# A change to a kernel

A Trainium2 kernel in raw Bass. Each change is traced through the code before it is run; then its result is given, and at the end why.

## The inputs

From the reference program:

~~~python
kernel_name = 'mk_audio_tower_d1_tok_audfeat512_r4_913191'
~~~

The reference program's inputs, by name, type and shape:

~~~text
x: float32 [16, 32, 750]
L0_tok_W_ve: float32 [128, 32]
L0_tok_b_ve: float32 [128]
L0_tok_W_lin: float32 [128, 128]
L0_tok_b_lin: float32 [128]
L0_attn_wq: float32 [128, 128]
L0_attn_bq: float32 [128]
L0_attn_wk: float32 [128, 128]
L0_attn_bk: float32 [128]
L0_attn_wv: float32 [128, 128]
L0_attn_bv: float32 [128]
L0_attn_wg: float32 [128, 128]
L0_attn_bg: float32 [128]
L0_ffn_Wr: float32 [128, 8]
L0_ffn_W1: float32 [8, 128, 512]
L0_ffn_b1: float32 [8, 512]
L0_ffn_W2: float32 [8, 512, 128]
L0_ffn_b2: float32 [8, 128]
~~~

## The kernel

This version passes the check below. Parts that the changes do not touch are left out, as marked.

~~~python
from contextlib import ExitStack
import numpy as np
import concourse.bass as bass
from concourse import mybir
F32 = mybir.dt.float32
BF16 = mybir.dt.bfloat16
I32 = mybir.dt.int32
U32 = mybir.dt.uint32
ALU = mybir.AluOpType
ACT = mybir.ActivationFunctionType
AX_X = mybir.AxisListType.X
B, CH, T, D = 16, 32, 750, 128
H, DH = 8, 16
C = 125
NC = T // C
HALF = NC // 2
N = B * T
E, F, CAP = 8, 512, 1024
FT = F // 128
G = CAP // 128
TILES = N // C
RUN = 4
# ... lines 23 to 25 left out
RSTD_AT = D + E + 1
# ... lines 27 to 35 left out
        self.no, self.pair, self.slot = no, pair, slot
def item(no):
    return Item(no, no // 2, no % 2)
def early(it, n):
    return it is not None and isinstance(it.no, int) and it.no < n
# ... lines 41 to 50 stand in the diff
POWER_AT = {PER_BLOCK * j - 3: j for j in range(1, BLOCKS)}
SPREAD_AT = {PER_BLOCK * j - 2: j for j in range(1, BLOCKS)}
def unit_order():
    order = [("n0", 0), ("n1", 0), ("w", 0), ("r0", 0), ("r1", 0)]
    for n in range(-1, B + 1):
        own, after, before = 0 <= n < B, n + 1 < B, n >= 1
        if after:
# ... lines 58 to 85 stand in the diff
    def laid(a, n):
        return np.zeros((128, n)) if a is None else a
    p = np.arange(128)
# ... lines 89 to 97 stand in the diff
        "lin_bias": laid(lin_bias, 1),
        "router": laid(router, E),
        "centre": np.eye(128) - 1.0 / 128,
        "same_item": (p[:, None] // CH == p[None, :] // CH),
        "eps": np.full((128, 1), EPS),
        "block_mean": (p[:, None] // CH == np.arange(BLOCKS)[None, :]) / 128.0,
# ... lines 104 to 118 stand in the diff
        "k_of": np.broadcast_to(np.arange(1, 4)[None, :], (128, 3)),
# ... lines 120 to 125 stand in the diff
            (np.arange(B)[None, :] * NC + np.arange(NC)[:, None]).reshape(-1)])[None, :],
            (128, (128 + G) * RUN + TILES)),
    }
    at = 0
# ... lines 130 to 134 left out
    return np.ascontiguousarray(np.concatenate(cols, axis=1))
def program(nc, x, w1, b1, w2, b2, consts, bias_row, out):
# ... lines 137 to 142 left out
    with ExitStack() as ctx:
# ... lines 144 to 147 left out
        def sem(name):
            return ctx.enter_context(nc.semaphore(name))
        cst = sb("cst", [128, consts.shape[1]])
        numbers16 = sb("numbers16", [128, (128 + G) * RUN + TILES], BF16)
        def const(name, rows=128):
            at, n = CONSTS[name]
            return cst[0:rows, at:at + n]
# ... lines 155 to 158 left out
        def s1(name, shape, dt=F32):
            return stage1.enter_context(nc.sbuf_tensor(name, shape, dt))
# ... lines 161 to 175 left out
        prod = s1("prod", [128, T])
        var_tok = s1("var_tok", [C, NC, PER_BLOCK])
        rstd_tok = s1("rstd_tok", [C, NC, PER_BLOCK])
        rstd_wide = s1("rstd_wide", [C, NC, PER_BLOCK, CH])
        s_norm = [s1(f"s_norm{k}", [128, T]) for k in range(2)]
# ... lines 181 to 196 stand in the diff
            return stage1.enter_context(nc.psum_tensor(name, shape, F32))
        bank = p1("bank", [128, BANKS, 512])
        ps_score = p1("ps_score", [128, 4, 512])
        embedding_in = sem("embedding_in")
        consts_in = sem("consts_in")
# ... lines 202 to 206 left out
        zeros_set = sem("zeros_set")
# ... lines 208 to 211 left out
        rstd1_done = sem("rstd1_done")
        rstd_spread = sem("rstd_spread")
        normed = sem("normed")
        e_loaded = [sem(f"e_loaded{k}") for k in range(PER_BLOCK)]
        r_loaded = [sem(f"r_loaded{k}") for k in range(PER_BLOCK)]
# ... lines 217 to 228 stand in the diff
        moments2_step = sem("moments2_step")
        rstd2_done = sem("rstd2_done")
        row_done = sem("row_done")
# ... lines 232 to 236 left out
        def chunk(c):
            return slice(c * C, (c + 1) * C)
        def half_of(k):
            return slice(k * HALF * C, (k + 1) * HALF * C)
        def bank_of(unit, no):
            return bank[:, AT[(unit, no)] % BANKS, :]
        def all_steps(step):
            for n in range(-1, B + 2):
                own = n if 0 <= n < B else None
                after = n + 1 if n + 1 < B else None
                before = n - 1 if 1 <= n <= B else None
                last = n - 2 if n >= 2 else None
                step(n, own, after, before, last)
        @block.sync
        def _(sp):
# ... lines 252 to 254 left out
            sp.dma_start(cst[:, FIRST:], consts[:, FIRST:]).then_inc(consts_in, 16)
            for at in (0, 64):
                sp.dma_start(w_raw[at + CH + 1:at + CH + 2, :, :].rearrange("p k d -> p (k d)"),
                             bias_row[:, :]).then_inc(consts_in, 16)
            def load(it):
                j, lo, slot = it // PER_BLOCK, it % PER_BLOCK * CH, it % PER_BLOCK
                mine = slice(lo, lo + CH)
                if it < PER_BLOCK:
                    sp.wait_ge(ones_set, 4 * PER_BLOCK)
                sp.wait_ge(smooth_done, j + 1)
                if j:
                    sp.wait_ge(filled["o1"], it - PER_BLOCK + 1)
                for at in (0, 64):
                    sp.dma_start(r_in[slot][at:at + CH, :], smooth[mine, j, :]).then_inc(r_loaded[slot], 16)
                sp.wait_ge(normed, 2 * j + 2)
                sp.wait_ge(read["r1"], j + 1)
                if j:
                    sp.wait_ge(filled["u2"], it - PER_BLOCK + 1)
# ... lines 273 to 278 left out
            def step(n, own, after, before, last):
# ... lines 280 to 286 left out
                if before is not None:
                    slot = before % 2
                    sp.wait_ge(read["o1"], before + 1)
# ... lines 290 to 293 left out
        def _(pe):
            pe.wait_ge(embedding_in, 16 * 2)
            pe.matmul(bank[:, 1, 0:CH + 1], const("lin_T"), const("ve"), start=True, stop=True)
            pe.matmul(bank[:, 2, 0:E], const("centre"), const("router"), start=True, stop=True).then_inc(setup_pe, 1)
            pe.wait_ge(setup_act, 1)
            pe.matmul(bank[:, 3, 0:CH + 1], const("centre"), we_d[:, :], start=True, stop=True).then_inc(setup_pe, 1)
            pe.wait_ge(setup_act, 2)
            centred = wec_d[:, 0:CH].unsqueeze(1).broadcast_to([D, PER_BLOCK, CH])
            for g in range(PER_BLOCK):
                rows = slice(g * CH, (g + 1) * CH)
                pe.matmul(bank[rows, 0, 0:128], wec_d[:, 0:CH], centred, start=True, stop=True, skip_group_check=True)
                pe.matmul(bank[rows, 0, 128:129], wec_d[:, 0:CH], wec_d[:, CH:CH + 1], start=True, stop=True,
                          skip_group_check=True)
# ... lines 307 to 311 left out
            def projection_weights():
                pe.wait_ge(consts_in, 16 * 3)
# ... lines 314 to 316 left out
            def keep_warm(n):
                for k in range(n):
                    pe.matmul(ps_score[:, 3, :], const("centre"), const("projections"), start=True, stop=True)
            def claim(unit, no):
                at = AT[(unit, no)]
                if at >= BANKS:
                    former, of = ORDER[at - BANKS]
                    if former[0] == "a":
                        pe.wait_ge(gated, batch_no(of, int(former[1])) + 1)
                    else:
                        pe.wait_ge(read[former], of + 1)
                return bank[:, at % BANKS, :]
# ... lines 329 to 376 stand in the diff
                    pe.wait_ge(setup_act, 3)
                    pe.wait_ge(squares_set, 1)
                pe.wait_ge(smooth_done, j + 1)
                for k in range(2):
                    ps = claim(f"n{k}", j)
                    pe.matmul(ps[:, 0:HALF * C], a_blk[:, :], smooth[:, j, half_of(k)], start=True,
                              stop=True).then_inc(filled[f"n{k}"], 1)
            def variance_unit(j):
                pe.wait_ge(read["n1"], j + 1)
                ps = claim("w", j)
# ... lines 387 to 389 left out
                m.then_inc(filled["w"], 1)
            def spread_units(j):
                pe.wait_ge(rstd_spread, j + 1)
                for k in range(2):
                    ps = claim(f"r{k}", j)
# ... lines 395 to 397 left out
                    m.then_inc(filled[f"r{k}"], 1)
            def feature_units(it, k):
                slot = it % PER_BLOCK
                if k == 0:
                    pe.wait_ge(e_loaded[slot], (it // PER_BLOCK + 1) * 64)
                for name, w, at in (("q", 0, 0), ("k", 1, 64)):
                    ps = claim(f"{name}{k}", it)
                    pe.matmul(ps[:, 0:HALF * C], w_raw[at:at + CH + 2, w, :], e_in[slot][at:at + CH + 2, half_of(k)],
                              start=True, stop=True).then_inc(filled[f"{name}{k}"], 1)
# ... lines 407 to 410 left out
            def token_units(it):
                ps = [claim(f"u{k}", it) for k in range(2)]
                for t in range(2):
                    for k, at in enumerate((0, 64)):
                        m = token_unit(it, ps[k], k, t, at)
                        if t:
                            m.then_inc(filled[f"u{k}"], 1)
            def last_tokens_and_gate(it):
                ps = claim("u2", it)
                for k in range(2):
                    m = token_unit(it, ps, 2, k, 0)
                    if k:
                        m.then_inc(filled["u2"], 1)
# ... lines 424 to 443 stand in the diff
                ps = [claim(f"o{k}", it) for k in range(2)]
                for c in range(HALF):
                    for k, at in enumerate((0, 64)):
# ... lines 447 to 456 stand in the diff
            projection_weights()
            variance_unit(0)
            keep_warm(8)
            spread_units(0)
            keep_warm(11)
            pe.wait_ge(setup_act, 4)
            def step(n, own, after, before, last):
                if own is not None:
                    scores(own, 1)
                if after is not None:
                    feature_units(after, 0)
# ... lines 468 to 491 stand in the diff
            act.dma_start(xin[:, 0, :], x_rows[0:128, :]).then_inc(x_in[0], 16)
            for j in range(1, BLOCKS):
                act.dma_start(xin[:, j, :], x_rows[j * 128:(j + 1) * 128, :]).then_inc(x_in[j], 16)
            act.wait_ge(setup_pe, 1)
            act.activation(we_d[:, 0:CH], bank[:, 1, 0:CH], ACT.Copy, scale=0.5 * ALPHA)
            act.activation(we_d[:, CH:CH + 1], bank[:, 1, CH:CH + 1], ACT.Identity, bias=const("lin_bias"))
            act.copy(o_rhs[:, D:D + E], bank[:, 2, 0:E]).then_inc(setup_act, 1)
            act.wait_ge(setup_pe, 2)
            act.copy(wec_d[:, :], bank[:, 3, 0:CH + 1]).then_inc(setup_act, 1)
# ... lines 501 to 503 left out
            act.activation(b_eps[:, :], bank[0:C, 2, 0:1], ACT.Identity, bias=const("eps", C),
                           scale=1.0 / D).then_inc(setup_act, 1)
            act.wait_ge(setup_pe, 4)
            act.copy(h_w[0:CH + 1, :], ps_score[0:CH + 1, 0, 0:D + E])
            act.copy(h_w[64:64 + CH + 1, :], ps_score[64:64 + CH + 1, 0, 0:D + E])
            act.wait_ge(setup_pe, 5)
            for at in (0, 64):
                i = act.copy(w_raw[at:at + CH + 1, :, :].rearrange("p k d -> p (k d)"), ps_score[at:at + CH + 1, 1, :])
# ... lines 512 to 527 stand in the diff
                    act.wait_ge(rows_out[it % 2], it // 2 * 16)
                act.wait_ge(filled[f"o{k}"], it + 1)
                act.copy(row_sb[it % 2][:, k * HALF:(k + 1) * HALF, 0:D + E],
                         bank_of(f"o{k}", it)[0:C, 0:HALF * (D + E)].rearrange("p (c d) -> p c d", d=D + E)
                         ).then_inc(read[f"o{k}"], 1)
            def gates(it):
                if it >= 2:
# ... lines 535 to 550 stand in the diff
            def keep_rstd(j):
                if j >= 2:
                    for k in range(PER_BLOCK):
                        act.wait_ge(e_loaded[k], (j - 1) * 64)
                for k in range(2):
                    act.wait_ge(normed, 2 * j + k + 1)
                    act.copy(rstd_rows[j % 2][:, half_of(k)], bank_of(f"r{k}", j)[:, 0:HALF * C]
                             ).then_inc(read[f"r{k}"], 1)
            def keep_logits(it):
                act.wait_ge(row_done, it + 1)
# ... lines 561 to 581 stand in the diff
            fills = 0
            for k in range(PER_BLOCK):
                for part in (e_in[k][CH:CH + 2, :], e_in[k][64 + CH:64 + CH + 2, :], r_in[k][CH:CH + 1, :],
                             r_in[k][64 + CH:64 + CH + 1, :]):
                    if fills:
                        pool.wait_ge(ones_set, fills)
# ... lines 588 to 616 stand in the diff
                    pool.wait_ge(rows_out[it % 2], it // 2 * 16)
                pool.tensor_tensor(row_sb[it % 2][:, :, RSTD_AT], moments2[:, :, 1], const("half", C)[:, 0:NC],
# ... lines 619 to 639 stand in the diff
            dve.memset(keep9[:, :], 1.0 - ALPHA)
            dve.memset(diff[:, 0:1], 0.0).then_inc(diff_done, 1)
            def smooth_diff(j):
# ... lines 643 to 645 left out
                dve.tensor_tensor(diff[:, 1:T], xin[:, j, 1:T], xin[:, j, 0:T - 1], ALU.subtract).then_inc(diff_done, 1)
            def smooth_forward(j):
                dve.wait_ge(diff_done, 2 * j + 2)
                dve.tensor_scalar(last_diff[:, :], diff[:, T - 1:T], 1.0 / ALPHA, None, ALU.mult).then_inc(diff_done, 1)
                if j:
                    dve.wait_ge(smooth_done, j)
                dve.tensor_tensor_scan(fwd[:, :], keep9[:, :], diff[:, :], 0.0, ALU.mult, ALU.add).then_inc(fwd_done, 1)
# ... lines 653 to 660 left out
            def norm_products(j):
                dve.wait_ge(setup_act, 3)
                if j:
                    dve.wait_ge(filled["w"], j)
                dve.wait_ge(smooth_done, j + 1)
                for k in range(2):
                    dve.wait_ge(filled[f"n{k}"], j + 1)
                    dve.scalar_tensor_tensor(prod[:, half_of(k)], bank_of(f"n{k}", j)[:, 0:HALF * C], a_twice[:, 0:1],
                                             smooth[:, j, half_of(k)], ALU.add, ALU.mult).then_inc(read[f"n{k}"], 1)
# ... lines 670 to 681 stand in the diff
                                rstd_tok[:, :, :].rearrange("p c b -> p (c b)").unsqueeze(2)
                                .broadcast_to([C, NC * PER_BLOCK, CH])).then_inc(rstd_spread, 1)
            def norm_rows(j):
                if j >= 2:
                    for k in range(PER_BLOCK):
                        dve.wait_ge(e_loaded[k], (j - 1) * 64)
                for k in range(2):
# ... lines 689 to 705 stand in the diff
                    dve.wait_ge(gate_done, it + 1)
# ... lines 707 to 735 stand in the diff
                                       products[:, :, :].rearrange("p v m -> p (v m)"), 0.0, ALU.mult,
# ... lines 737 to 744 stand in the diff
                                  bank_of(f"u{k}", it)[0:C, :].rearrange("p (t d) -> p t d", t=2)[:, :, 0:D],
                                  const("k_decay", C).unsqueeze(1).broadcast_to([C, 2, D]),
                                  ALU.mult).then_inc(keys_read, 1)
            def norm_stats(it, k):
                src = row_sb[it % 2]
                dve.wait_ge(read[f"o{k}"], it + 1)
                for c in range(k * HALF, (k + 1) * HALF):
                    i = dve.bn_stats(stats2[:, c, :], src[:, c, 0:D])
                i.then_inc(stats2_done, 1)
            def norm_moments(it):
                dve.wait_ge(stats2_done, 2 * it + 2)
                if it:
                    dve.wait_ge(row_done, it)
                for c in range(NC):
                    i = dve.bn_aggr(moments2[:, c, :], stats2[:, c, :])
                i.then_inc(moments2_step, 1)
                dve.wait_ge(moments2_step, 2 * it + 1)
                dve.tensor_scalar(moments2[:, :, 1], moments2[:, :, 1], EPS, None, ALU.add).then_inc(moments2_step, 1)
            def finish_rows(it):
                row = row_sb[it % 2]
                dve.wait_ge(rstd2_done, it + 1)
                dve.scalar_tensor_tensor(row[:, :, MEAN_AT], moments2[:, :, 0], -1.0, row[:, :, RSTD_AT],
                                         ALU.mult, ALU.mult)
                dve.tensor_tensor(row[:, :, D:D + E], row[:, :, D:D + E],
                                  row[:, :, RSTD_AT].unsqueeze(2).broadcast_to([C, NC, E]), ALU.mult
                                  ).then_inc(row_done, 1)
# ... lines 771 to 775 left out
            dve.tensor_tensor(a_blk[:, :], bank[:, 0, 0:128], const("same_item"), ALU.mult).then_inc(squares_set, 1)
# ... lines 777 to 779 left out
            variances(0)
            smooth_backward(1)
            smooth_sum(1)
            spread_rstd(0)
            norm_rows(0)
# ... lines 785 to 818 stand in the diff
                    spread_rstd(POWER_AT[n])
            all_steps(step)
# ... lines 821 to 955 left out
        def _(pe):
# ... lines 957 to 967 left out
            with pe.Fori(0, ROUNDS // UNROLL) as i:
                for j in range(UNROLL):
                    r = i * UNROLL + j
                    pe.wait_ge(thresholds_set, r + 1)
                    pe.matmul(banks[5][:, 0:3], const("same_expert"), const("sign_base"), start=True, stop=False,
                              skip_group_check=True)
                    pe.wait_ge(counted_act, r + 1)
                    pe.matmul(banks[5][:, 1:3], const("same_expert"), sign_sums[:, :], start=False, stop=False,
                              skip_group_check=True)
                    pe.wait_ge(counted_dve, r + 1)
                    pe.matmul(banks[5][:, 0:2], const("same_twice"), counts[:, :], start=False, stop=True,
                              skip_group_check=True).then_inc(totals_done, 1)
            pe.wait_ge(rows_ranked, 1)
            pe.matmul(banks[4][:, 0:1], const("earlier_row"), sure_rank[:, T - 1:T], start=True, stop=True)
            pe.matmul(banks[4][:, 1:2], const("earlier_row"), band_rank[:, T - 1:T], start=True, stop=False,
                      skip_group_check=True)
            pe.matmul(banks[4][:, 1:2], const("same_expert"), sure_rank[:, T - 1:T], start=False, stop=True,
                      skip_group_check=True).then_inc(offsets_done, 1)
# ... lines 986 to 1317 left out
~~~

## The check

Each version is built for the chip and then run in the instruction-level simulator with its race detector on. The run must end, and the outputs must be finite and agree with the reference within bounds. A version can fail by a data race, a semaphore race, a deadlock, NaN or inf, wrong values, a read of memory that it has not written, or a refusal by the build. The simulator fills memory that was never written with NaN and refuses most reads of bytes that still belong to an earlier tile. The race detector takes semaphore waits and drains, with what follows from them, as order. Queue order serves between TensorE's matmuls and transposes, except in the row-tile case below; on another engine it does not order a compute instruction's write after an earlier compute instruction's read, whatever the distance. It also counts as data races, when nothing orders them, two engines on one PSUM bank and 32-partition quadrant, reads included; two matmuls from different row tiles of one tiling mode into one bank and quadrant; and two Pool instructions in which different Q7 cores both read or both write the same 16 partitions, the cores being counted from each operand's start partition. A wait on an engine's compute instruction covers its earlier compute instructions. Most reads of SBUF or PSUM bytes last written under another tensor's name are refused, padding included.

## Change 1, to the kernel above

~~~diff
--- before.py
+++ after.py
@@ -41,10 +41,8 @@
 BANKS = 4
 BLOCKS = 4
 PER_BLOCK = B // BLOCKS
-SUB = 64
-SUBS = (slice(0, SUB), slice(SUB, C))
-BATCH = NC // 2
-STATES = 2 * NC - 1
+BATCH = 2
+BATCHES = NC // BATCH
 SMOOTH_AT = {PER_BLOCK * j - 6: j for j in range(2, BLOCKS)}
 NORM_AT = {PER_BLOCK * j - 5: j for j in range(1, BLOCKS)}
 VARIANCE_AT = {PER_BLOCK * j - 4: j for j in range(1, BLOCKS)}
@@ -58,28 +56,30 @@
             order += [("q0", n + 1), ("k0", n + 1), ("q1", n + 1), ("k1", n + 1)]
         if n in SPREAD_AT:
             order += [("r0", SPREAD_AT[n]), ("r1", SPREAD_AT[n])]
-        if before:
-            order += [("o0", n - 1), ("o1", n - 1)]
+        if own:
+            order += [("a0", n)]
+        if after:
+            order += [("u0", n + 1), ("u1", n + 1), ("u2", n + 1), ("g0", n + 1), ("g1", n + 1)]
         if n in VARIANCE_AT:
             order += [("w", VARIANCE_AT[n])]
         if own:
-            order += [("a00", n), ("a01", n)]
+            order += [("a1", n)]
         if after:
-            order += [("u0", n + 1), ("u1", n + 1), ("u2", n + 1), ("g0", n + 1), ("g1", n + 1)]
+            order += [("s", n + 1)]
+        if before:
+            order += [("o0", n - 1), ("o1", n - 1)]
         if n in NORM_AT:
             order += [("n0", NORM_AT[n]), ("n1", NORM_AT[n])]
         if own:
-            order += [("a10", n), ("a11", n)]
-        if after:
-            order += [("s0", n + 1), ("s1", n + 1)]
+            order += [("a2", n)]
     return order
 ORDER = unit_order()
 AT = {u: k for k, u in enumerate(ORDER)}
 UNITS = sorted({u for u, _ in ORDER if u[0] != "a"})
 def batch_no(it_no, b):
-    return it_no * 2 + b
-def tiles_of(b):
-    return range((1 - b) * BATCH, (2 - b) * BATCH)
+    return it_no * BATCHES + b
+def first_of(b):
+    return NC - BATCH * (b + 1)
 CONSTS = {}
 FIRST = D + CH + 1 + 1 + E + 128 + 128 + 1 + 4 + 128
 def constants(lin_T=None, ve=None, lin_bias=None, router=None, projections=None):
@@ -89,9 +89,6 @@
     head = p // DH
     gamma = 1.0 - 2.0 ** (-5.0 - head.astype(np.float64))
     i = np.arange(C)
-    local = np.where(p < SUB, p, p - SUB)
-    sizes = np.array([s.stop - s.start for s in SUBS])
-    hop = gamma[:, None] ** sizes[(STATES - 1 - np.arange(STATES)) % 2][None, :]
     parts = {
         "lin_T": laid(lin_T, D),
         "ve": laid(ve, CH + 1),
@@ -104,15 +101,12 @@
         "ident": np.eye(128),
         "projections": laid(projections, 4 * D),
         "ones": np.ones((128, 128)),
-        "mask": ((local[:, None, None] >= np.arange(SUB)[None, None, :]) * gamma[None, ::DH, None] ** local[:, None, None]
-                 ).reshape(128, H * SUB),
-        "gate_decay": gamma[:, None] ** (-local[None, :C]) / np.sqrt(DH),
-        "k_decay": gamma[None, :] ** local[:, None],
-        "state_decay": np.broadcast_to((hop * (np.arange(STATES) > 0))[:, None, :], (128, 32, STATES)
-                                       ).reshape(128, 32 * STATES),
-        "pair_decay": ((head[:, None, None] % 2 == np.arange(32)[None, :, None] // DH) * hop[:, None, :]
-                       ).reshape(128, 32 * STATES),
-        "parity": head[:, None] % 2 == np.arange(2)[None, :],
+        "mask": ((p[:, None, None] >= i[None, None, :]) * gamma[None, ::DH, None] ** p[:, None, None]).reshape(128, H * C),
+        "gate_decay": gamma[:, None] ** (-i[None, :]) / np.sqrt(DH),
+        "k_decay": gamma[None, :] ** p[:, None],
+        "state_decay": np.where(np.arange(NC - 1)[None, None, :] > 0, gamma[:, None, None] ** C,
+                                np.zeros((128, 32, NC - 1))).reshape(128, 32 * (NC - 1)),
+        "pair_decay": (head[:, None] % 2 == np.arange(32)[None, :] // DH) * gamma[:, None] ** C,
         "same_expert": (p[:, None] % E == p[None, :] % E),
         "earlier_row": (p[:, None] % E == p[None, :] % E) & (p[:, None] // E < p[None, :] // E),
         "expert_of": (p[:, None] % E == np.arange(E)[None, :]),
@@ -120,6 +114,7 @@
         "same_twice": 2.0 * (p[:, None] % E == p[None, :] % E),
         "sign_base": np.broadcast_to(np.array([0, T - DVE_PART, T])[None, :], (128, 3)),
         "partition": p[:, None],
+        "parity": head[:, None] % 2 == np.arange(2)[None, :],
         "half": np.full((128, NC * PER_BLOCK), -0.5),
         "numbers": np.broadcast_to(np.concatenate([
             np.repeat(np.arange(128), RUN), np.repeat(np.arange(G), RUN),
@@ -181,16 +176,16 @@
         rstd_rows = [s1(f"rstd_rows{k}", [128, T]) for k in range(2)]
         e_in = [s1(f"e_in{k}", [98, T]) for k in range(PER_BLOCK)]
         r_in = [s1(f"r_in{k}", [97, T]) for k in range(PER_BLOCK)]
-        q = s1("q", [D, 2, NC, 2 * SUB])
-        q_pair = s1("q_pair", [D, 2, 2, NC, 2 * SUB])
+        q = [s1(f"q{k}", [D, T]) for k in range(2)]
+        q_pair = [s1(f"q_pair{k}", [D, 2, T]) for k in range(2)]
         k_feat = [s1(f"k_feat{k}", [D, T]) for k in range(2)]
         k_tok = s1("k_tok", [C, NC, D])
-        v_split = s1("v_split", [C, 2, NC, 2 * D])
-        gate = s1("gate", [D, 2, NC, 2 * SUB])
-        prob = [s1(f"prob{k}", [C, H // 2, BATCH, 2, SUB]) for k in range(2)]
-        attn = [s1(f"attn{k}", [D, NC, 2 * SUB]) for k in range(2)]
-        products = s1("products", [D, 32, STATES])
-        state = [s1(f"state{k}", [D, 32, STATES]) for k in range(2)]
+        v_split = [s1(f"v_split{k}", [C, NC, 2 * D]) for k in range(2)]
+        gate = [s1(f"gate{k}", [D, T]) for k in range(2)]
+        prob = [s1(f"prob{k}", [C, H // 2, BATCH, 2, C]) for k in range(2)]
+        attn = [s1(f"attn{k}", [D, T]) for k in range(2)]
+        products = s1("products", [D, 32, NC - 1])
+        state = [s1(f"state{k}", [D, 32, NC - 1]) for k in range(2)]
         stats2 = s1("stats2", [C, NC, 6])
         moments2 = s1("moments2", [C, NC, 2])
         def p1(name, shape):
@@ -217,12 +212,12 @@
         filled = {u: sem(f"filled_{u}") for u in UNITS}
         read = {u: sem(f"read_{u}") for u in UNITS}
         keys_read = sem("keys_read")
-        paired = sem("paired")
         valued = sem("valued")
         gated = sem("gated")
         scored = sem("scored")
-        masked = sem("masked")
-        state_step = sem("state_step")
+        low_masked = sem("low_masked")
+        high_copied = sem("high_copied")
+        high_masked = sem("high_masked")
         state_done = sem("state_done")
         gate_done = sem("gate_done")
         stats2_done = sem("stats2_done")
@@ -329,48 +324,43 @@
             def scores(it, b):
                 no = batch_no(it, b)
                 if b == 0:
-                    pe.wait_ge(paired, 2 * it + 2)
                     pe.wait_ge(read["k1"], it + 1)
                 if no:
-                    pe.wait_ge(masked, no)
-                for t, c in enumerate(tiles_of(b)):
-                    for half, sub in enumerate(SUBS):
-                        for g in range(4):
-                            rows = slice(32 * g, 32 * g + 32)
-                            m = pe.matmul(ps_score[sub, g, t * 128:(t + 1) * 128],
-                                          k_feat[it % 2][rows, c * C + sub.start:c * C + sub.stop],
-                                          q_pair[rows, it % 2, :, c, half * SUB:(half + 1) * SUB],
-                                          start=True, stop=True, skip_group_check=True)
+                    pe.wait_ge(low_masked, no)
+                    pe.wait_ge(high_copied, no)
+                for t in range(BATCH):
+                    mine = chunk(first_of(b) + t)
+                    for g in range(4):
+                        rows = slice(32 * g, 32 * g + 32)
+                        m = pe.matmul(ps_score[0:C, g, t * 2 * C:(t + 1) * 2 * C], k_feat[it % 2][rows, mine],
+                                      q_pair[it % 2][rows, :, mine], start=True, stop=True, skip_group_check=True)
                 m.then_inc(scored, 1)
             def values(it, b):
                 no = batch_no(it, b)
-                out = [claim(f"a{b}{half}", it) for half in range(2)]
+                out = claim(f"a{b}", it)
                 if b == 0:
                     pe.wait_ge(state_done, it + 1)
                     for k in range(3):
                         pe.wait_ge(read[f"u{k}"], it + 1)
-                begun = [False, False]
-                for t, c in enumerate(tiles_of(b)):
-                    for half in range(2):
-                        m = STATES - 1 - 2 * c - half
-                        if m < 0:
-                            continue
+                begun = False
+                for t in range(BATCH):
+                    c = first_of(b) + t
+                    if c == NC - 1:
+                        continue
+                    for g in range(4):
+                        rows = slice(32 * g, 32 * g + 32)
+                        pe.matmul(out[rows, t * C:(t + 1) * C], state[it % 2][rows, :, NC - 2 - c],
+                                  q[it % 2][rows, chunk(c)], start=not begun, stop=False, skip_group_check=True)
+                    begun = True
+                pe.wait_ge(low_masked, no + 1)
+                pe.wait_ge(high_masked, no + 1)
+                for t in range(BATCH):
+                    for e in range(2):
                         for g in range(4):
                             rows = slice(32 * g, 32 * g + 32)
-                            pe.matmul(out[half][rows, t * SUB:(t + 1) * SUB], state[it % 2][rows, :, m],
-                                      q[rows, it % 2, c, half * SUB:(half + 1) * SUB],
-                                      start=not begun[half], stop=False, skip_group_check=True)
-                        begun[half] = True
-                pe.wait_ge(masked, no + 1)
-                for t, c in enumerate(tiles_of(b)):
-                    for e in range(2):
-                        for half, sub in enumerate(SUBS):
-                            for g in range(4):
-                                rows = slice(32 * g, 32 * g + 32)
-                                m = pe.matmul(out[half][rows, t * SUB:(t + 1) * SUB],
-                                              v_split[sub, it % 2, c, e * D + 32 * g:e * D + 32 * g + 32],
-                                              prob[no % 2][sub, g, t, e, :],
-                                              start=False, stop=(e == 1), skip_group_check=True)
+                            m = pe.matmul(out[rows, t * C:(t + 1) * C],
+                                          v_split[it % 2][:, first_of(b) + t, e * D + 32 * g:e * D + 32 * g + 32],
+                                          prob[no % 2][:, g, t, e, :], start=False, stop=(e == 1), skip_group_check=True)
                 m.then_inc(valued, 1)
             def norm_units(j):
                 if j == 0:
@@ -424,20 +414,17 @@
                     pe.matmul(claim(f"g{k}", it)[:, 0:HALF * C], w_raw[64:64 + CH + 2, 3, :],
                               e_in[it % PER_BLOCK][64:64 + CH + 2, half_of(k)],
                               start=True, stop=True).then_inc(filled[f"g{k}"], 1)
-            def state_units(it):
-                ps = [claim(f"s{half}", it) for half in range(2)]
+            def state_unit(it):
                 pe.wait_ge(keys_read, it * 3 + 3)
                 pe.wait_ge(read["u2"], it + 1)
-                for m in range(STATES):
-                    c, half = divmod(STATES - m, 2)
-                    sub = SUBS[half]
-                    v = v_split[sub, it % 2, c, :].rearrange("p (a d) -> p a d", d=DH)
+                ps = claim("s", it)
+                for c in range(NC - 1, 0, -1):
+                    at = (NC - 1 - c) * 32
+                    v = v_split[it % 2][:, c, :].rearrange("p (a d) -> p a d", d=DH)
                     for g in range(4):
-                        i = pe.matmul(ps[half][g * 32:(g + 1) * 32, m // 2 * 32:m // 2 * 32 + 32],
-                                      k_tok[sub, c, g * 32:(g + 1) * 32], v[:, 2 * g:2 * g + 10:9, :],
-                                      start=True, stop=True, skip_group_check=True)
-                    if m >= STATES - 2:
-                        i.then_inc(filled[f"s{half}"], 1)
+                        m = pe.matmul(ps[g * 32:(g + 1) * 32, at:at + 32], k_tok[:, c, g * 32:(g + 1) * 32],
+                                      v[:, 2 * g:2 * g + 10:9, :], start=True, stop=True, skip_group_check=True)
+                m.then_inc(filled["s"], 1)
             def output_units(it):
                 slot = it % PER_BLOCK
                 pe.wait_ge(r_loaded[slot], (it // PER_BLOCK + 1) * 32)
@@ -447,10 +434,10 @@
                         pe.matmul(ps[k][0:C, c * (D + E):(c + 1) * (D + E)],
                                   r_in[slot][at:at + CH + 1, chunk(k * HALF + c)], h_w[at:at + CH + 1, :],
                                   start=(c == 0), stop=False, skip_group_check=True)
-                pe.wait_ge(gated, batch_no(it, 1) + 1)
+                pe.wait_ge(gated, batch_no(it, BATCHES - 1) + 1)
                 for k in range(2):
                     for c in range(HALF):
-                        m = pe.matmul(ps[k][0:C, c * (D + E):(c + 1) * (D + E)], attn[it % 2][:, k * HALF + c, 0:C],
+                        m = pe.matmul(ps[k][0:C, c * (D + E):(c + 1) * (D + E)], attn[it % 2][:, chunk(k * HALF + c)],
                                       o_rhs[:, :], start=False, stop=True, skip_group_check=True)
                     m.then_inc(filled[f"o{k}"], 1)
             norm_units(0)
@@ -468,24 +455,30 @@
                     feature_units(after, 1)
                 if n in SPREAD_AT:
                     spread_units(SPREAD_AT[n])
-                if before is not None:
-                    output_units(before)
+                if own is not None:
+                    values(own, 0)
+                if n < 0:
+                    keep_warm(4)
+                if own is not None:
+                    scores(own, 2)
+                if after is not None:
+                    token_units(after)
+                    last_tokens_and_gate(after)
                 if n in VARIANCE_AT:
                     variance_unit(VARIANCE_AT[n])
                 if own is not None:
-                    values(own, 0)
+                    values(own, 1)
                 if n < 0:
-                    keep_warm(8)
+                    keep_warm(4)
                 if after is not None:
                     scores(after, 0)
-                    token_units(after)
-                    last_tokens_and_gate(after)
+                    state_unit(after)
+                if before is not None:
+                    output_units(before)
                 if n in NORM_AT:
                     norm_units(NORM_AT[n])
                 if own is not None:
-                    values(own, 1)
-                if after is not None:
-                    state_units(after)
+                    values(own, 2)
             all_steps(step)
         @block.scalar
         def _(act):
@@ -512,16 +505,21 @@
             i.then_inc(setup_act, 1)
             def features(it, k):
                 act.wait_ge(filled[f"q{k}"], it + 1)
-                if k == 0:
-                    if it >= 2:
-                        act.wait_ge(valued, batch_no(it - 1, 0))
-                    else:
-                        act.wait_ge(zeros_set, 4)
-                act.copy(q[:, it % 2, k * HALF:(k + 1) * HALF, 0:C],
-                         bank_of(f"q{k}", it)[:, 0:HALF * C].rearrange("p (c i) -> p c i", i=C)
-                         ).then_inc(read[f"q{k}"], 1)
+                if k == 0 and it >= 2:
+                    act.wait_ge(valued, batch_no(it - 1, 0))
+                src = bank_of(f"q{k}", it)[:, 0:HALF * C]
+                for e in range(2):
+                    act.activation(q_pair[it % 2][:, e, half_of(k)], src, ACT.Copy, scale=const("parity")[:, e:e + 1])
+                act.copy(q[it % 2][:, half_of(k)], src).then_inc(read[f"q{k}"], 1)
                 act.wait_ge(filled[f"k{k}"], it + 1)
                 act.copy(k_feat[it % 2][:, half_of(k)], bank_of(f"k{k}", it)[:, 0:HALF * C]).then_inc(read[f"k{k}"], 1)
+            def copy_scores(it, b):
+                no = batch_no(it, b)
+                act.wait_ge(scored, no + 1)
+                if no >= 2:
+                    act.wait_ge(valued, no - 1)
+                act.copy(prob[no % 2][:, 2:4, :, :, :].rearrange("p g t e i -> p g (t e i)"),
+                         ps_score[0:C, 2:4, 0:BATCH * 2 * C]).then_inc(high_copied, 1)
             def rows(it, k):
                 if k == 0 and it >= 2:
                     act.wait_ge(h2_out[it % 2], it // 2 * 16)
@@ -535,16 +533,18 @@
                     act.wait_ge(gated, batch_no(it - 1, 0))
                 for k in range(2):
                     act.wait_ge(filled[f"g{k}"], it + 1)
-                    act.activation(gate[:, it % 2, k * HALF:(k + 1) * HALF, 0:C],
-                                   bank_of(f"g{k}", it)[:, 0:HALF * C].rearrange("p (c i) -> p c i", i=C),
+                    act.activation(gate[it % 2][:, half_of(k)], bank_of(f"g{k}", it)[:, 0:HALF * C],
                                    ACT.Silu).then_inc(read[f"g{k}"], 1)
             def values_out(it, k):
-                if k == 0 and it >= 2:
-                    act.wait_ge(valued, batch_no(it - 1, 0))
+                if k == 0:
+                    if it >= 2:
+                        act.wait_ge(valued, batch_no(it - 1, 0))
+                    else:
+                        act.wait_ge(zeros_set, it + 1)
                 act.wait_ge(keys_read, it * 3 + k + 1)
                 first = NC - 2 - 2 * k
                 src = bank_of(f"u{k}", it)[0:C, :].rearrange("p (t g e d) -> p t g e d", t=2, e=2, d=DH)
-                dst = v_split[:, it % 2, first:first + 2, :].rearrange("p t (w g e d) -> p t w g e d", w=2, e=2, d=DH)
+                dst = v_split[it % 2][:, first:first + 2, :].rearrange("p t (w g e d) -> p t w g e d", w=2, e=2, d=DH)
                 for e in range(2):
                     i = act.copy(dst[:, :, e, :, e, :], src[:, :, 4:8, e, :])
                 i.then_inc(read[f"u{k}"], 1)
@@ -561,21 +561,27 @@
                 act.copy(logits[:, :, it * E:(it + 1) * E], row_sb[it % 2][:, :, D:D + E]).then_inc(logits_kept, 1)
             keep_rstd(0)
             def step(n, own, after, before, last):
+                if own is not None:
+                    copy_scores(own, 1)
                 if after is not None:
                     features(after, 0)
                     features(after, 1)
                 if n in SPREAD_AT:
                     keep_rstd(SPREAD_AT[n])
+                if own is not None:
+                    copy_scores(own, 2)
+                if after is not None:
+                    values_out(after, 0)
+                    values_out(after, 1)
+                    values_out(after, 2)
+                    gates(after)
+                if after is not None:
+                    copy_scores(after, 0)
                 if last is not None:
                     keep_logits(last)
                 if before is not None:
                     rows(before, 0)
                     rows(before, 1)
-                if after is not None:
-                    values_out(after, 0)
-                    values_out(after, 1)
-                    values_out(after, 2)
-                    gates(after)
             all_steps(step)
         @block.gpsimd
         def _(pool):
@@ -588,29 +594,26 @@
                     pool.memset(part, 1.0).then_inc(ones_set, 1)
                     fills += 1
             pool.wait_ge(ones_set, fills)
-            pool.memset(q[:, :, :, C:], 0.0).then_inc(zeros_set, 1)
-            pool.memset(q_pair[:, :, :, :, C:].rearrange("p a e c i -> p (a e c) i"), 0.0).then_inc(zeros_set, 1)
-            pool.memset(gate[:, :, :, C:], 0.0).then_inc(zeros_set, 1)
-            pool.memset(v_split[:, :, :, :], 0.0).then_inc(zeros_set, 1)
-            def pair_queries(it, k):
-                pool.wait_ge(read[f"q{k}"], it + 1)
-                if k == 0:
-                    if it >= 2:
-                        pool.wait_ge(scored, batch_no(it - 1, 0))
-                    else:
-                        pool.wait_ge(consts_in, 16 * 3)
-                for e in range(2):
-                    i = pool.tensor_scalar(q_pair[:, it % 2, e, k * HALF:(k + 1) * HALF, 0:C],
-                                           q[:, it % 2, k * HALF:(k + 1) * HALF, 0:C], const("parity")[:, e:e + 1], None,
-                                           ALU.mult)
-                i.then_inc(paired, 1)
-            def first_rstd(j):
-                pool.wait_ge(read["w"], j + 1)
-                if j:
-                    pool.wait_ge(rstd_spread, j)
-                pool.tensor_tensor(rstd_tok[:, :, :].rearrange("p c b -> p (c b)"),
-                                   var_tok[:, :, :].rearrange("p c b -> p (c b)"), const("half", C), ALU.pow
-                                   ).then_inc(rstd1_done, 1)
+            for k in range(2):
+                pool.memset(v_split[k][:, :, :], 0.0).then_inc(zeros_set, 1)
+            def mask_high(it, b):
+                no = batch_no(it, b)
+                if no == 0:
+                    pool.wait_ge(consts_in, 16 * 3)
+                pool.wait_ge(high_copied, no + 1)
+                high = prob[no % 2][:, 2:4, :, :, :].rearrange("p g t e i -> p g t (e i)")
+                pool.tensor_tensor(high, high, const("mask", C).rearrange("p (g i) -> p g i", g=4)[:, 2:4, :].unsqueeze(2)
+                                   .broadcast_to([C, 2, BATCH, 2 * C]), ALU.mult).then_inc(high_masked, 1)
+            def first_rstd(j, pieces=range(3)):
+                if 0 in pieces:
+                    pool.wait_ge(read["w"], j + 1)
+                    if j:
+                        pool.wait_ge(rstd_spread, j)
+                n = NC // 3
+                for k in pieces:
+                    pool.tensor_tensor(rstd_tok[:, k * n:(k + 1) * n, :].rearrange("p c b -> p (c b)"),
+                                       var_tok[:, k * n:(k + 1) * n, :].rearrange("p c b -> p (c b)"),
+                                       const("half", C)[:, 0:n * PER_BLOCK], ALU.pow).then_inc(rstd1_done, 1)
             def second_rstd(it):
                 pool.wait_ge(moments2_step, 2 * it + 2)
                 if it >= 2:
@@ -619,21 +622,29 @@
                                    ALU.pow).then_inc(rstd2_done, 1)
             def decay_gate(it):
                 pool.wait_ge(read["g1"], it + 1)
-                g = gate[:, it % 2, :, 0:C]
+                g = gate[it % 2][:, :].rearrange("p (c i) -> p c i", i=C)
                 pool.tensor_tensor(g, g, const("gate_decay").unsqueeze(1).broadcast_to([D, NC, C]),
                                    ALU.mult).then_inc(gate_done, 1)
             pool.wait_ge(consts_in, 16 * 3)
             first_rstd(0)
             def step(n, own, after, before, last):
-                if after is not None:
-                    pair_queries(after, 0)
-                    pair_queries(after, 1)
-                if n in POWER_AT:
-                    first_rstd(POWER_AT[n])
+                j = POWER_AT.get(n)
+                if own is not None:
+                    mask_high(own, 1)
+                if j:
+                    first_rstd(j, (0,))
+                if last is not None:
+                    second_rstd(last)
+                if own is not None:
+                    mask_high(own, 2)
+                if j:
+                    first_rstd(j, (1,))
                 if after is not None:
                     decay_gate(after)
-                if before is not None:
-                    second_rstd(before)
+                if after is not None:
+                    mask_high(after, 0)
+                if j:
+                    first_rstd(j, (2,))
             all_steps(step)
         @block.vector
         def _(dve):
@@ -670,12 +681,12 @@
             def variances(j):
                 dve.wait_ge(filled["w"], j + 1)
                 if j:
-                    dve.wait_ge(rstd1_done, j)
+                    dve.wait_ge(rstd1_done, 3 * j)
                 dve.tensor_scalar(var_tok[:, :, :].rearrange("p c b -> p (c b)"),
                                   bank_of("w", j)[0:C, 0:NC * PER_BLOCK], b_eps[:, 0:1], None, ALU.add
                                   ).then_inc(read["w"], 1)
             def spread_rstd(j):
-                dve.wait_ge(rstd1_done, 1 + j)
+                dve.wait_ge(rstd1_done, 3 * (1 + j))
                 if j:
                     dve.wait_ge(filled["r1"], j)
                 dve.tensor_copy(rstd_wide[:, :, :, :].rearrange("p c b s -> p (c b) s"),
@@ -689,17 +700,15 @@
                     dve.wait_ge(filled[f"r{k}"], j + 1)
                     dve.tensor_tensor(s_norm[j % 2][:, half_of(k)], bank_of(f"r{k}", j)[:, 0:HALF * C],
                                       smooth[:, j, half_of(k)], ALU.mult).then_inc(normed, 1)
-            def mask_scores(it, b):
+            def mask_low(it, b):
                 no = batch_no(it, b)
                 dve.wait_ge(scored, no + 1)
                 if no >= 2:
                     dve.wait_ge(valued, no - 1)
-                for lo in (0, 2):
-                    i = dve.tensor_tensor(prob[no % 2][:, lo:lo + 2, :, :, :].rearrange("p g t e i -> p g t (e i)"),
-                                          ps_score[0:C, lo:lo + 2, 0:BATCH * 128].rearrange("p g (t i) -> p g t i", t=BATCH),
-                                          const("mask", C).rearrange("p (g i) -> p g i", g=4)[:, lo:lo + 2, :].unsqueeze(2)
-                                          .broadcast_to([C, 2, BATCH, 128]), ALU.mult)
-                i.then_inc(masked, 1)
+                dve.tensor_tensor(prob[no % 2][:, 0:2, :, :, :].rearrange("p g t e i -> p g t (e i)"),
+                                  ps_score[0:C, 0:2, 0:BATCH * 2 * C].rearrange("p g (t i) -> p g t i", t=BATCH),
+                                  const("mask", C).rearrange("p (g i) -> p g i", g=4)[:, 0:2, :].unsqueeze(2)
+                                  .broadcast_to([C, 2, BATCH, 2 * C]), ALU.mult).then_inc(low_masked, 1)
             def gated_out(it, b):
                 no = batch_no(it, b)
                 if b == 0:
@@ -707,29 +716,18 @@
                     if it >= 2:
                         dve.wait_ge(filled["o1"], it - 1)
                 dve.wait_ge(valued, no + 1)
-                first = AT[(f"a{b}0", it)] % BANKS
-                lo, hi = tiles_of(b).start, tiles_of(b).stop
-                to = attn[it % 2][:, lo:hi, :].rearrange("p t (h i) -> p t h i", h=2)
-                by = gate[:, it % 2, lo:hi, :].rearrange("p t (h i) -> p t h i", h=2)
-                if first + 1 < BANKS:
-                    i = dve.tensor_tensor(to, bank[:, first:first + 2, 0:BATCH * SUB].rearrange("p h (t i) -> p t h i", i=SUB),
-                                          by, ALU.mult)
-                else:
-                    for half in range(2):
-                        ps = bank_of(f"a{b}{half}", it)[:, 0:BATCH * SUB].rearrange("p (t i) -> p t i", i=SUB)
-                        i = dve.tensor_tensor(to[:, :, half, :], ps, by[:, :, half, :], ALU.mult)
-                i.then_inc(gated, 1)
+                mine = slice(first_of(b) * C, (first_of(b) + BATCH) * C)
+                dve.tensor_tensor(attn[it % 2][:, mine], bank_of(f"a{b}", it)[:, 0:BATCH * C], gate[it % 2][:, mine],
+                                  ALU.mult).then_inc(gated, 1)
             def states(it):
+                dve.wait_ge(filled["s"], it + 1)
                 if it:
                     dve.wait_ge(state_done, it)
-                for half in (1, 0):
-                    n = NC - 1 + half
-                    dve.wait_ge(filled[f"s{half}"], it + 1)
-                    dve.tensor_tensor(products[:, :, 1 - half::2],
-                                      bank_of(f"s{half}", it)[:, 0:n * 32].rearrange("p (m v) -> p v m", v=32),
-                                      const("pair_decay").rearrange("p (v m) -> p v m", v=32)[:, :, 1 - half::2],
-                                      ALU.mult).then_inc(read[f"s{half}"], 1)
-                dve.wait_ge(read["s0"], it + 1)
+                dve.tensor_tensor(products[:, :, :],
+                                  bank_of("s", it)[:, 0:(NC - 1) * 32].rearrange("p (m v) -> p v m", v=32),
+                                  const("pair_decay").unsqueeze(2).broadcast_to([D, 32, NC - 1]),
+                                  ALU.mult).then_inc(read["s"], 1)
+                dve.wait_ge(read["s"], it + 1)
                 if it >= 2:
                     dve.wait_ge(valued, batch_no(it - 1, 0))
                 dve.tensor_tensor_scan(state[it % 2][:, :, :].rearrange("p v m -> p (v m)"), const("state_decay"),
@@ -737,8 +735,7 @@
                                        ALU.add).then_inc(state_done, 1)
             def keys(it, k):
                 if k == 0 and it:
-                    for half in range(2):
-                        dve.wait_ge(filled[f"s{half}"], it)
+                    dve.wait_ge(filled["s"], it)
                 dve.wait_ge(filled[f"u{k}"], it + 1)
                 first = NC - 2 - 2 * k
                 dve.tensor_tensor(k_tok[:, first:first + 2, :],
@@ -785,34 +782,39 @@
             def step(n, own, after, before, last):
                 j = SMOOTH_AT.get(n)
                 if own is not None:
-                    states(own)
-                    mask_scores(own, 1)
+                    mask_low(own, 1)
                 if last is not None:
-                    finish_rows(last)
+                    norm_stats(last, 0)
+                    norm_stats(last, 1)
+                    norm_moments(last)
                 if j:
                     smooth_diff(j)
                 if n in SPREAD_AT:
                     norm_rows(SPREAD_AT[n])
-                if j:
-                    smooth_forward(j)
-                if n in VARIANCE_AT:
-                    variances(VARIANCE_AT[n])
                 if own is not None:
                     gated_out(own, 0)
+                if own is not None:
+                    mask_low(own, 2)
                 if after is not None:
                     for k in range(3):
                         keys(after, k)
-                    mask_scores(after, 0)
+                if n in VARIANCE_AT:
+                    variances(VARIANCE_AT[n])
+                if j:
+                    smooth_forward(j)
+                if last is not None:
+                    finish_rows(last)
+                if own is not None:
+                    gated_out(own, 1)
+                if after is not None:
+                    mask_low(after, 0)
+                    states(after)
                 if n in NORM_AT:
                     norm_products(NORM_AT[n])
-                if before is not None:
-                    norm_stats(before, 0)
-                    norm_stats(before, 1)
-                    norm_moments(before)
                 if j:
                     smooth_backward(j)
                 if own is not None:
-                    gated_out(own, 1)
+                    gated_out(own, 2)
                 if j:
                     smooth_sum(j)
                 if n in POWER_AT:
~~~

### Trace

1. Hunks, in order.
 - Constants: `BATCH=2`, `BATCHES=3`; `SUB`, `SUBS`, `STATES`, `tiles_of` go and `first_of` comes.
 - Unit order: `a0`, `a1`, `a2`, one `s`, and `o0/o1` late in the step.
 - Tables: `mask`, `k_decay`, `state_decay`, `pair_decay` at tile size 125; `parity` moves.
 - Buffers: `q`, `q_pair`, `gate`, `v_split`, `attn` become pairs without padding; `prob` is [125,4,2,2,125].
 - Semaphores: `paired`, `masked`, `state_step` go; `low_masked`, `high_copied`, `high_masked` come.
 - PE: `scores`, `values`, `state_unit`, `output_units`, step order.
 - ACT: builds `q_pair`, adds `copy_scores`, new `zeros_set` wait.
 - Pool: two memsets, `mask_high`, three-piece `first_rstd`, `second_rstd(last)`.
 - DVE: `mask_low`, `gated_out`, `states`, `keys`, step order; `rstd1_done` counts by threes.

2. Space per partition. `prob` 12288 to 16000 B; `q`, `gate`, `attn` -144 each; `q_pair` -288; `products` -768; `state` -1536. Const columns: mask 512 to 1000 (+1952 B), state_decay 352 to 160 (-768), pair_decay 352 to 32 (-1280). The net is +592 B, small. PSUM stays at 4 + 4 banks.

3. Does PE claim banks in the order of `ORDER`? A middle step gives q0 k0 q1 k1, a0, u0 u1 u2 g0 g1, a1, s, o0 o1, a2. PE issues features, `values(own,0)`, tokens and gate, `values(own,1)`, `state_unit`, `output_units`, `values(own,2)`: the same, with r after k1, w after g1 and n after o1 in both.
 Formers four back: q0←s, k0←o0, q1←o1, k1←a2(n-1), a0←q0, u0←k0, u1←q1, u2←k1, g0←a0, g1←u0, a1←u1, s←u2, o0←g0, o1←g1, a2←a1. Each has a wait in `claim`; `int(former[1])` parses "a0".

4. Can those claims form a cycle? g0 needs `gated` of (n,0); DVE reaches `gated_out(own,0)` after `mask_low(own,1)` and the statistics of item n-2, whose `rows` ACT issued in step n-1. a1 needs read u1: ACT needs `keys_read`, and DVE runs `keys` after `mask_low(own,2)`, which needs `scored` 3n+3 and `valued` 3n+1, both issued by PE before the tokens. a2 needs `gated_out(own,1)`, which precedes `mask_low(after,0)`. No cycle appears.
 First trip, n=-1: AT of q0 is 5 (former n1), s is 14 (former u1), n0(1) is 15 (former u2), n1(1) is 16 (former g0). In step 0, k0 is 18 (former s, read by `states(0)` in step -1). Last trips: a0(15) follows s(15), o0(15) follows a1(15). All were read earlier.
 With r: r0←q0, u1←r0, whose `keep_rstd` waits `normed`; DVE does `norm_rows` before `gated_out`. With w at n=4 and n=8: o1←w, read by `variances` after `keys`. These close too.

5. Scores. `ps_score[0:C, g, t*250:(t+1)*250]` ends at column 500, inside one bank; row tile g writes only bank g. Reuse waits `low_masked, no` and `high_copied, no`. DVE reads banks 0-1 and ACT banks 2-3, so they never meet. `keep_warm` writes bank 3 only at n=-1, before any scores there; its tiling mode is the full array, not the 32-row mode.

6. Is `prob[no%2]` overwritten early? Both writers wait `valued, no - 1`, so batch no-2 is finished; that batch had waited `high_masked`, covering Pool too. PE order is scores(n,1), values(n,0), scores(n,2), values(n,1), scores(n+1,0), values(n,2): two buffers suffice. Pool's in-place multiply waits `high_copied, no + 1`, is SBUF only, and PE waits `high_masked, no + 1`.

7. Accumulation bits in `values`. For b=0, c=4 has `start=True` once per quadrant, c=5 is skipped; its columns 125..249 have clear bits, so e=0 overwrites and e=1 adds. For b=1 and b=2, t=0 starts and t=1's state product overwrites clear columns. PSUM's rule in the Trainium skill (`first_mm` clears bank × quadrant, a later matmul overwrites where clear) gives the right sums. Quadrant g gets the 32-row tile g and then full-row matmuls, another tiling mode, so no two row tiles of one mode share a quadrant.

8. Numbers. Key j of tile c+1 lies 125+j-i from query i. `k_decay` gives γ^j, `pair_decay` γ^125, `gate_decay` γ^-i. Scan entry 0 is tile 5, used by c=4 through `NC-2-c`=0; entry 1 is γ^125·S0 plus tile 4. The zero at m=0 restarts each v. Mask group 250g+125e+i is head 2g+e, matching `parity` e on rows 32g. The slice `2g:2g+10:9` takes heads 2g and 2g+1. Consistent.

9. `q_pair` on ACT: do the removed `paired` and `consts_in` waits matter? `scores` waits `read["k1"]`, from a later ACT instruction. `parity` was loaded before PE passed `consts_in` 48 in `projection_weights`, and ACT waits `filled["q0"]` after it. ACT's Trainium skill page allows a per-partition scale pointer, and Copy with a PSUM source is already used. Reuse waits `valued` 3(it-1), so item it-2 is finished.

10. `v_split`: columns that no copy fills come from the two memsets; ACT waits `zeros_set, it + 1`, then for it≥2 `valued` 3(it-1). Both memsets start at partition 0, so each Q7 core keeps its partitions; the earlier fills at other starts are closed by `wait_ge(ones_set, fills)`. `q` and `gate` no longer have padding to read.

11. `first_rstd` pieces cover tiles 0-1, 2-3, 4-5, with 8 of 24 `half` columns each. Waits are 3j and 3(1+j). Piece 0's `rstd_spread` wait precedes the others on the same queue. Piece 2 follows `mask_high(after,0)`, and DVE's `spread_rstd` comes after `mask_low(after,0)`.

12. Norm moved to `last`: `norm_stats(n-2)`, Pool `second_rstd(n-2)`, `finish_rows(n-2)` and ACT `keep_logits(n-2)` run in step n. `stats2` reuse: DVE had waited `moments2_step` after the previous aggregates. `moments2` reuse waits `row_done, it`. ACT `rows(n-1)` uses the other `row_sb`. The SP step body is mostly left out; its printed wait on `read["o1"]` of `before` is met within the step. Steps run to 17, so item 15 is completed.

13. `attn` reuse waits `filled["o1"], it - 1`, the output of it-2, issued in step it-1. `products` waits `state_done, it`, the scan waits `read["s"], it + 1`; `state` waits `valued` 3(it-1); `k_tok` waits `filled["s"], it`. All have their lines.

14. No fault was found. The riskiest new access is the shared `prob` half written by ACT, rewritten by Pool and read by PE, closed by `pe.wait_ge(high_masked, no + 1)` and `act.wait_ge(valued, no - 1)`. What remains is the unprinted SP body and operand checks on the scaled Copy. The forecast is a pass.

Verdict before the run: it passes the check (chance of passing: 87 in 100).

### Result

The version passed the check. It also gave the right result on a Trainium2 chip.

## Why change 1 passed

A near version deadlocked:

~~~text
DeadlockException: Deadlock detected!
simulate(): machine quiescent with 43 timeline(s) still parked — deadlock:
  core 0 I-1104: parked on SemWait { wait: SyncWait { sync_type: semaphore, id: 155, ant_name: Some("read_s"), wait_mode: sem_ge_imm, wait_value: Some(5), wait_reg: None }, receive_overhead_ns: 29 }
  core 0 I-144: parked on SemWait { wait: SyncWait { sync_type: semaphore, id: 172, ant_name: Some("row_done"), wait_mode: sem_ge_imm, wait_value: Some(3), wait_reg: None }, receive_overhead_ns: 0 }
[cut]
~~~

From that version to this one:

~~~diff
--- before.py
+++ after.py
@@ -783,5 +783,4 @@
                 j = SMOOTH_AT.get(n)
                 if own is not None:
-                    states(own)
                     mask_low(own, 1)
                 if last is not None:
@@ -810,4 +809,5 @@
                 if after is not None:
                     mask_low(after, 0)
+                    states(after)
                 if n in NORM_AT:
                     norm_products(NORM_AT[n])
~~~

The tightest place is step 3. `NORM_AT` puts block 2 there (4·2 − 5 = 3), so `ORDER` runs g1(4), a1(3), s(4), o0(2), o1(2), n0(2), n1(2), a2(3). Four banks rotate, so n1(2) takes the bank of s(4), and `claim` makes PE wait `read["s"]` ≥ 5. On DVE, `norm_products(2)` waits `filled["n1"]` in the same step. `states(after)` stands before it, reads s(4) and raises `read["s"]` to 5, so PE goes on.

The near version has `states(own)` at the head of the step, so s(4) is read only in step 4. DVE is then held in step 3 by `filled["n1"]`, and PE by `read_s` with value 5. The first line of the message fits this. Its waiter is likely PE, since n1(2) is the only unit that claims the bank of s(4). `row_done` at 3 needs `finish_rows(2)`, which DVE reaches only in step 4, so that line is a consequence; its waiter is not named. The rule comes from the code: where DVE reads both a unit and its former, the former's read must come earlier in DVE's order than DVE's wait for that unit. Ordinary steps survive the old place, because there q0 follows s and nothing in DVE's same step needs q0.

The trace in hindsight. The forecast was right. Steps 3 and 4 decided it, but only in part: they list q0←s for a middle step and k0(1)←s for step 0, then close r and w. Steps 3 and 7 with a norm unit, where n1←s, were not run by hand, so "No cycle appears" was not earned for them. The line `states(after)` ahead of `norm_products` was never named as the closing one. Step 5 is false in "keep_warm writes bank 3 only at n=-1": `keep_warm(8)` and `keep_warm(11)` also run before `all_steps`, harmlessly, since no scores exist yet. Step 2's net of +592 B recounts correctly. Step 12 rested partly on the left-out SP body; the result settles that doubt and the scaled Copy.

To carry over. When units share rotating PSUM banks and a change moves the reader of one, list the former of every unit in each kind of step, the rare ones included. Then, where one engine reads both, check that it reads that former before it waits for the unit that takes its bank.
